# A change to a kernel

A Trainium2 kernel in raw Bass. Each change is traced through the code before it is run; then its result is given, and at the end why.

## The inputs

The reference program's inputs, by name, type and shape:

~~~text
x: float32 [8, 256, 256]
ctx_1024: float32 [8, 256, 256]
L0_attn_Wq: float32 [6, 256, 256]
L0_attn_bq: float32 [6, 256]
L0_attn_Wk: float32 [6, 256, 256]
L0_attn_bk: float32 [6, 256]
L0_attn_Wv: float32 [6, 256, 256]
L0_attn_bv: float32 [6, 256]
L0_attn_Wo: float32 [6, 256, 256]
L0_attn_bo: float32 [6, 256]
L0_attn_g1: float32 [6, 256]
L0_attn_be1: float32 [6, 256]
L0_attn_W1: float32 [6, 256, 1024]
L0_attn_b1: float32 [6, 1024]
L0_attn_W2: float32 [6, 1024, 256]
L0_attn_b2: float32 [6, 256]
L0_attn_g2: float32 [6, 256]
L0_attn_be2: float32 [6, 256]
L0_attn_gf: float32 [256]
L0_attn_bf: float32 [256]
L0_xattn_wq1: float32 [16, 16, 16]
L0_xattn_wk1: float32 [16, 16, 16]
L0_xattn_wq2: float32 [16, 16, 16]
L0_xattn_wk2: float32 [16, 16, 16]
L0_xattn_wv: float32 [16, 16, 16]
L0_xattn_wo: float32 [256, 256]
L0_xattn_gain: float32 []
L0_ffn_cn_w1: float32 [256, 256]
L0_ffn_cn_b1: float32 [256]
L0_ffn_cn_w2: float32 [256, 128]
L0_ffn_cn_b2: float32 [128]
L0_ffn_cn_w3: float32 [128, 64]
L0_ffn_cn_b3: float32 [64]
L0_ffn_cn_w4: float32 [64, 1]
L0_ffn_cn_b4: float32 [1]
L0_ffn_gc_w1: float32 [256, 128]
L0_ffn_gc_b1: float32 [128]
L0_ffn_gc_w2: float32 [128, 64]
L0_ffn_gc_b2: float32 [64]
L0_ffn_gc_w3: float32 [64, 1]
L0_ffn_gc_b3: float32 [1]
L0_ffn_adaptive_range: float32 [1]
~~~

## The kernel

This version passes the check below. Parts that the changes do not touch are left out, as marked.

~~~python
from collections import namedtuple
from contextlib import ExitStack
import concourse.bass as bass
from concourse import mybir
F32 = mybir.dt.float32
F32R = mybir.dt.float32r
ALU = mybir.AluOpType
ACT = mybir.ActivationFunctionType
AX = mybir.AxisListType
P = 128
D = 256
KC = D // P
B, S = 8, 256
T = B * S
TT = 512
NT = T // TT
SB = TT // P
# ... lines 18 to 28 left out
def wait(eng, sem, value):
    if isinstance(value, int) and value <= 0:
        return
    eng.wait_ge(sem, value)
def encoder(nc, ctx, consts, X, dram, inputs, out):
# ... lines 34 to 40 left out
    def sem(name):
        return ctx.enter_context(nc.semaphore("e_" + name))
# ... lines 43 to 52 left out
    names_a = ["Wq", "Wk", "Wv", "Wo"]
# ... lines 54 to 57 left out
    raw_a = sb_att("raw_a", [4, KC, D])
    raw_m = sb_att("raw_m", [KC * DFF])
    xT_hi, xT_lo = sb_att("xT_hi", [KC, TT], F32R), sb_att("xT_lo", [KC, TT], F32R)
    k_hi, k_lo = sb_att("k_hi", [KC, TT], F32R), sb_att("k_lo", [KC, TT], F32R)
    hi = {w: sb_att(w + "_hi", [KC, D], F32R) for w in names_a}
    lo = {w: sb_att(w + "_lo", [KC, D], F32R) for w in names_a}
    qkT = sb_att("qkT", [2 * KC, TT])
# ... lines 65 to 69 left out
    aT, a_nrm = qkT[:, KC:2 * KC, :], ktok[:, :, :, :].rearrange("p b c n -> p b (c n)")
# ... lines 71 to 74 left out
    hi["W1"], lo["W1"] = sb("W1_hi", [KC, DFF], F32R), sb("W1_lo", [KC, DFF], F32R)
    hi["W2"], lo["W2"] = sb("W2_hi", [FC, D], F32R), sb("W2_lo", [FC, D], F32R)
# ... lines 77 to 87 left out
    ps_sc = banks.enter_context(nc.psum_tensor("e_sc", [P, NR, TT], F32))
# ... lines 89 to 94 left out
    raw_qkv_loaded, raw_o_loaded, raw_1_loaded, raw_2_loaded = (
        sem("raw_qkv_loaded"), sem("raw_o_loaded"), sem("raw_1_loaded"), sem("raw_2_loaded"))
    bv_loaded, bo_loaded, ln1_rows_loaded = sem("bv_loaded"), sem("bo_loaded"), sem("ln1_rows_loaded")
    ln2_rows_loaded, rows_summed = sem("ln2_rows_loaded"), sem("rows_summed")
    xT_tr, qk_full, v_full, ktr_full = sem("xT_tr"), sem("qk_full"), sem("v_full"), sem("ktr_full")
    kv_full, sc_full, out_full = sem("kv_full"), sem("sc_full"), sem("out_full")
    wo_full = sem("wo_full")
    yT_tr, h_full, m_full = sem("yT_tr"), sem("h_full"), sem("m_full")
    xT_hi_done, qk_exp, ktok_done, aT_hi_done = sem("xT_hi_done"), sem("qk_exp"), sem("ktok_done"), sem("aT_hi_done")
    yT_hi_done, gelu_done = sem("yT_hi_done"), sem("gelu_done")
    qx_hi_done, k_hi_done = sem("qx_hi_done"), sem("k_hi_done")
    qkv_hi, o_hi, w1_hi, w2_hi = sem("qkv_hi"), sem("o_hi"), sem("w1_hi"), sem("w2_hi")
    xT_lo_done, qk_min, phi_done, qx_lo_done, vx_done = sem("xT_lo_done"), sem("qk_min"), sem("phi_done"), sem("qx_lo_done"), sem("vx_done")
    kv_done, am_done, ob_done, aT_lo_done = sem("kv_done"), sem("am_done"), sem("ob_done"), sem("aT_lo_done")
    norm_step, x_moved = sem("norm_step"), sem("x_moved")
    NORM = 4
    yT_lo_done = sem("yT_lo_done")
    z_done = {i: sem(f"z{i}_done") for i in (1, 2)}
    st_done = {i: sem(f"st{i}_done") for i in (1, 2)}
    mv_done = {i: sem(f"mv{i}_done") for i in (1, 2)}
    ve_done = {i: sem(f"ve{i}_done") for i in (1, 2)}
    xn_done = {i: sem(f"xn{i}_done") for i in (1, 2)}
    ln_done = {i: sem(f"ln{i}_done") for i in (1, 2)}
    qk_bias_set = sem("qk_bias_set")
    attn_set = sem("attn_set")
    rs_done = {i: sem(f"rs{i}_done") for i in (1, 2)}
    LNS = {1: 2, 2: 3}
    LAST_NORMED, LAST_SHIFTED, LAST_USED = (9, 11, 12, 13), (11, 15, 19, 23), 29
# ... lines 123 to 128 stand in the diff
            step(u // NT, u % NT, u, u < L * NT - 1, True, u < L * NT - 2)
    def split3(pe, out, stat, mov, first, last):
        pe.matmul(out, stat[0], mov[0], start=first, stop=False)
        pe.matmul(out, stat[0], mov[1], start=False, stop=False)
        return pe.matmul(out, stat[1], mov[0], start=False, stop=last)
    def blk(s):
        return slice(s * P, (s + 1) * P)
    att.close()
    banks.close()
    own.close()
    nxt = cross_stage(nc, ctx, consts, X, inputs, out)
    final = NT * L - 1
    with nc.Block() as block:
        @block.sync
        def _(sp):
            def load_attn_weights(l, which, done):
                for w in which:
                    sp.dma_start(raw_a[:, names_a.index(w)], dram[w][l, :, :].rearrange("(c p) n -> p c n", p=P)).then_inc(done, 16)
            def load_rows(l, which, rows, done):
                for n in which:
                    sp.dma_start(rows[n][:, :], dram[n][l, :].partition_broadcast(P)).then_inc(done, 16)
            def load_w1(l):
                sp.dma_start(raw_m[:, :].rearrange("p (c n) -> p c n", c=KC),
                             dram["W1"][l, :, :].rearrange("(c p) n -> p c n", p=P)).then_inc(raw_1_loaded, 16)
# ... lines 153 to 157 left out
            load_attn_weights(0, ["Wq", "Wk", "Wv"], raw_qkv_loaded)
            with nc.allow_non_contiguous_dma(reason="biases by partition, once"):
                for j, (n, c) in enumerate((n, c) for n in ("bq", "bk") for c in range(KC)):
# ... lines 161 to 173 left out
            load_rows(0, ["g2", "be2"], rows_m, ln2_rows_loaded)
            def move_x(t):
                wait(sp, xT_lo_done, 2 * t)
                wait(sp, x_moved, MOVED * (t - 1))
                sp.wait_ge(xT_tr, t + 2)
                for i in range(NR):
                    for j in range(NR):
                        sp.dma_start(x_raw[j * RH:(j + 1) * RH, :, blk(i)], x_blocks[i * RH:(i + 1) * RH, :, j, :]).then_inc(x_moved, 16)
            def step(l, q, u, attn, mlp, following):
                more = l < L - 1
                if l > 0 and q == 0:
                    sp.wait_ge(w1_lo, l + 1)
                    sp.wait_ge(w1_lo_rest, l + 1)
                    load_w2(l)
                if following:
                    move_x(u + 2)
                if l > 0 and q == 1:
                    sp.wait_ge(ln_done[2], NT * l)
                    load_rows(l, ["g2", "be2"], rows_m, ln2_rows_loaded)
                if more and q == 1:
                    sp.wait_ge(xbo_done, NT * l + NT)
                    load_rows(l + 1, ["bo"], rows_a, bo_loaded)
                if q < 0:
                    sp.wait_ge(w1_lo, 1)
# ... lines 198 to 204 stand in the diff
                    sp.wait_ge(w2_lo, l + 1)
                    load_w1(l + 1)
                if more and q == NT - 2:
                    sp.wait_ge(vx_done, 2 * (NT * l + NT))
                    load_rows(l + 1, ["bv"], rows_a, bv_loaded)
                if more and q == NT - 1:
                    sp.wait_ge(xb2_done, NT * l + NT)
                    load_rows(l + 1, ["g1", "be1"], rows_a, ln1_rows_loaded)
                    load_rows(l + 1, ["b2"], rows_m, ln1_rows_loaded)
                if l == L - 1 and q == 1:
                    inputs.load(sp)
            steps(step)
            sp.wait_ge(o_lo, L)
            sp.wait_ge(w2_lo, L)
            nxt.sync(sp)
        @block.tensor
        def _(pe):
            cross = nxt.tensor(pe)
            def mlp_down(s, d, layers):
                if s == 2:
                    pe.wait_ge(z_done[2], SB * d + 1)
                if s == 0:
                    pe.wait_ge(w2_lo, layers)
                for c in range(FC):
                    if s == 0:
                        pe.wait_ge(h_lo_done, FC * d + c + 1)
                    mm = split3(pe, down_bank(s), (h_hi[:, c, blk(s)], h_lo[:, c, blk(s)]),
                                (hi["W2"][:, c, :], lo["W2"][:, c, :]), c == 0, c == FC - 1)
                mm.then_inc(m_full, 1)
            def step(l, q, u, attn, mlp, following):
                t, d = u + 1, u - 1
                la = l + 1 if q == NT - 1 else l
                prev = u > 0
                if q < 0:
                    pe.wait_ge(consts["ready"], consts["count"])
                    pe.wait_ge(x0_loaded, 16)
                    for c in range(KC):
                        for s in range(SB):
                            mm = pe.transpose(ps_tr[c][:, blk(s)], X[:, s, blk(c)], ident[:, :])
                        mm.then_inc(xT_tr, 1)
                def qk(j):
                    w = names_a[j // KC]
                    for c in range(KC):
                        cols = blk(j % KC)
                        mm = split3(pe, qk_bank(j), (hi[w][:, c, cols], lo[w][:, c, cols]),
# ... lines 250 to 265 stand in the diff
                                mm = split3(pe, ps_sc[:, j, (s % 2) * D:(s % 2 + 1) * D],
                                            (xT_hi[:, c, blk(s)], xT_lo[:, c, blk(s)]),
                                            (hi["Wv"][:, c, :], lo["Wv"][:, c, :]), c == 0, c == KC - 1)
                        mm.then_inc(v_full, 1)
                if prev:
                    pe.wait_ge(ob_done, SB * u + SB)
                    mlp_down(0, d, l if q == 0 else l + 1)
                    mlp_down(1, d, None)
                if u == final:
                    pe.wait_ge(z_done[1], SB * NT * L)
                    cross.weights()
                    cross.context(0, cross.early(3))
                if attn:
                    pe.wait_ge(phi_done, 4 * t + 4)
                    for b in range(2):
                        for c in range(KC):
                            mm = pe.transpose(ps_pr[0][:, blk(b * KC + c)], qkT[:, KC + c, blk(2 * b + 1)], ident[:, :])
                    mm.then_inc(ktr_full, 1)
                if prev:
                    mlp_down(2, d, None)
                if attn:
                    pe.wait_ge(ktok_done, t + 1)
                    pe.wait_ge(vx_done, 2 * t + 2)
                    for b in range(2):
# ... lines 290 to 304 left out
                if prev:
                    if not attn:
                        pe.wait_ge(gelu_done, FC * u)
                    mlp_down(3, d, None)
                if u == final:
                    cross.values(0, cross.early(0))
                def mlp_up(m):
                    if m < 2:
                        if m == 1 and prev:
                            pe.wait_ge(z_done[2], SB * d + SB)
                        elif m == 0 and attn:
                            pe.wait_ge(ktok_done, t + 1)
                        elif m == 0:
                            pe.wait_ge(gelu_done, FC * u - 1)
                    else:
                        pe.wait_ge(gelu_done, FC * u + m - 1)
                    if m == 0:
                        pe.wait_ge(w1_lo, l + 1)
                        pe.wait_ge(w1_lo_rest, l + 1)
                        pe.wait_ge(yT_lo_done, 2 * u + 2)
                    for c in range(KC):
                        mm = split3(pe, ps_pr[m % 2][:, :], (hi["W1"][:, c, blk(m)], lo["W1"][:, c, blk(m)]),
                                    (yT_hi[:, c, :], yT_lo[:, c, :]), c == 0, c == KC - 1)
                    mm.then_inc(h_full, 1)
                def scores(s):
                    if s == 0:
                        pe.wait_ge(vx_done, 2 * t + 2)
# ... lines 332 to 340 stand in the diff
                                mm = pe.matmul(ps_sc[:, r, c * 2 * P:(c + 1) * 2 * P], k[rows, c, blk(s)], q2[rows, c, :, blk(s)],
                                               start=(k is k_hi and q2 is qx_hi), stop=(k is k_lo))
                    mm.then_inc(sc_full, 1)
                def out_block(s, g, rows):
                    return ps_tr[s % 2][rows, :].rearrange("p (c j i n) -> p c i j n", c=KC, j=NR, n=RH)[:, g // 2, g % 2]
                def attend(s):
                    if s > 1:
                        pe.wait_ge(ob_done, SB * t + s - 1)
                    elif mlp:
                        pe.wait_ge(yT_lo_done, 2 * u + 2)
                    if s % 2 == 0:
                        pe.wait_ge(kv_done, 2 * t + s // 2 + 1)
                        for g in range(4):
                            for a in range(NR):
                                rows = slice(a * RH, (a + 1) * RH)
                                pe.matmul(out_block(s, g, rows), kv[rows, s // 2, g // 2, g % 2, :], qkT[rows, g // 2, blk(s)],
                                          start=(g == 0), stop=False, skip_group_check=True)
                    for g in range(4):
                        pe.wait_ge(am_done, 2 * (SB * t + s) + g // 2 + 1)
                        for a in range(NR):
                            mm = pe.matmul(out_block(s, g, slice(a * RH, (a + 1) * RH)), vx[:, s, g // 2 * HC + 2 * a + g % 2, :],
                                           am[:, s % 2, g // 2, a, g % 2, :],
                                           start=(s % 2 == 1 and g == 0), stop=(g == 3), skip_group_check=True)
                    mm.then_inc(out_full, 1)
                if attn:
                    scores(0)
                if mlp:
                    mlp_up(0)
                    mlp_up(1)
                if u == final:
                    cross.x1_transpose(0, cross.early(1))
                for s in range(SB):
                    if attn and s + 1 < SB:
                        scores(s + 1)
                    if attn:
                        attend(s)
                    if mlp:
                        mlp_up(2 + s)
                    if u == final and s == 0:
                        cross.queries(0, 0, cross.early(2))
                if mlp:
                    mlp_up(6)
                    mlp_up(7)
                if attn:
# ... lines 385 to 391 stand in the diff
                            pe.wait_ge(gelu_done, FC * u + FC)
                            qk(1)
                        pe.wait_ge(aT_lo_done, 2 * t + s // 2 + 1)
                        for c in range(KC):
                            mm = split3(pe, ps_sc[:, s, 0:D], (aT_hi[:, c, blk(s)], aT_lo[:, c, blk(s)]),
                                        (hi["Wo"][:, c, :], lo["Wo"][:, c, :]), c == 0, c == KC - 1)
                        mm.then_inc(wo_full, 1)
            steps(step)
            cross.queries(0, 1, cross.early(3))
            mlp_down(0, final, L)
            cross.scores(0, 0)
            mlp_down(1, final, L)
            cross.scores(0, 1)
            mlp_down(2, final, L)
            cross.maxima(0)
            cross.scores(1, 0)
            mlp_down(3, final, L)
            cross.scores(1, 1)
            cross.maxima(1)
            cross.scores(2, 0)
            pe.wait_ge(z_done[2], SB * NT * L)
            cross.items()
        @block.scalar
        def _(act):
# ... lines 416 to 423 stand in the diff
                flat = hi[w][:, :, :].rearrange("p c n -> p (c n)")
# ... lines 425 to 432 stand in the diff
                def x_hi(t, c):
                    act.wait_ge(x_moved, MOVED * t)
                    act.activation(xT_hi[:, c, :].rearrange("p (s i n) -> p s i n", s=SB, i=NR),
                                   x_raw[:, c, :].rearrange("p (i s n) -> p s i n", i=NR, s=SB), ACT.Copy).then_inc(xT_hi_done, 1)
                if q < 0:
# ... lines 438 to 443 stand in the diff
                        act.wait_ge(qk_bias_set, 2)
                    col = t // NT * 2 * KC + j
                    act.activation(qkT[:, j, :], qk_bank(j), ACT.Relu, bias=qk_bias[:, col:col + 1], scale=-1.0).then_inc(qk_min, 1)
                def exp(j):
                    act.wait_ge(qk_min, 4 * t + j + 1)
                    act.activation(qkT[:, j, :], qkT[:, j, :], ACT.Exp, scale=-1.0).then_inc(qk_exp, 1)
                def normed(i, n, tile):
                    act.wait_ge(rs_done[i], LNS[i] * n + 2)
                    for s in range(SB):
                        x = X[:, tile * SB + s, :]
                        act.activation(x, x, ACT.Identity, bias=shift[i][:, s:s + 1], scale=rs[i][:, s:s + 1]).then_inc(xn_done[i], 1)
                if attn:
                    act.activation(table[:, :], consts["ident"][:, 0:1], ACT.Exp)
                    for j in range(2 * KC):
                        negative(j)
                        exp(j)
                        if mlp and j == 1:
                            normed(1, u, q)
                elif mlp:
                    normed(1, u, q)
                def gelu(m):
                    act.wait_ge(h_full, FC * u + m + 1)
                    if m >= HR:
                        act.wait_ge(h_lo_done, FC * u + m - HR + 1)
                    act.activation(h_f[:, m % HR, :], ps_pr[m % 2][:, :], ACT.Gelu, bias=h_bias[:, l * FC + m:l * FC + m + 1])
                    act.activation(h_hi[:, m, :], ps_pr[m % 2][:, :], ACT.Gelu, bias=h_bias[:, l * FC + m:l * FC + m + 1]).then_inc(gelu_done, 1)
                def head_pair_hi(c):
                    act.wait_ge(phi_done, 4 * t + c + 1)
                    for p in range(2):
                        act.activation(qx_hi[:, c, p, :], qkT[:, c, :], ACT.Copy, scale=parity[:, p:p + 1]).then_inc(qx_hi_done, 1)
                def key_hi(c):
                    act.wait_ge(phi_done, 4 * t + KC + c + 1)
                    act.activation(k_hi[:, c, :], qkT[:, KC + c, :], ACT.Copy).then_inc(k_hi_done, 1)
                def attn_hi(pair):
# ... lines 478 to 480 left out
                    act.activation(aT_hi[:, :, cols], aT[:, :, cols], ACT.Copy).then_inc(aT_hi_done, 1)
                if attn:
# ... lines 483 to 489 left out
                    act.activation(ktok[:, :, :, :], ps_pr[0][:, :].rearrange("p (b c n) -> p b c n", b=2, c=KC),
                                   ACT.Copy).then_inc(ktok_done, 1)
                if more and q == NT - 2:
                    act.wait_ge(raw_qkv_loaded, 48 * (l + 2))
                    act.wait_ge(v_full, 2 * t + 2)
                    w_qkv(l + 1)
                if q == NT - 1 and attn:
# ... lines 497 to 502 left out
                if mlp:
                    if u == 0:
                        act.wait_ge(rest_loaded, 16 * (1 + FC + KC))
                    for k, c in enumerate((1, 0)):
# ... lines 507 to 522 left out
                for s in range(SB):
# ... lines 524 to 529 left out
                    if s == 1 and u > 0 and attn:
                        normed(2, u - 1, (q - 1) % NT)
                    if following and s in (1, 2):
                        x_hi(t + 1, s - 1)
                    if s == 2 and attn:
# ... lines 535 to 540 left out
                if attn:
                    attn_hi(1)
                if more and q == NT - 1:
                    act.wait_ge(raw_1_loaded, 16 * (l + 2))
                    act.wait_ge(h_full, FC * u + FC)
                    w_m("W1", w1_hi, 0)
                    w_m("W1", w1_hi, 1)
            def last_normed(s):
                def piece():
                    if s == 0:
                        act.wait_ge(rs_done[2], LNS[2] * final + 2)
                    x = X[:, (NT - 1) * SB + s, :]
                    act.activation(x, x, ACT.Identity, bias=shift[2][:, s:s + 1], scale=rs[2][:, s:s + 1]).then_inc(xn_done[2], 1)
                return piece
            steps(step)
            cross.items({N: last_normed(s) for s, N in enumerate(LAST_NORMED)})
        @block.gpsimd
        def _(pool):
            cross = nxt.gpsimd(pool)
            def lo_part(w, raw, n, done):
                flat_hi = hi[w][:, :, :].rearrange("p c n -> p (c n)").bitcast(F32)
                flat_lo = lo[w][:, :, :].rearrange("p c n -> p (c n)")
                for j in range(n):
                    cols = slice(j * TT, (j + 1) * TT)
# ... lines 565 to 574 stand in the diff
            def w_m(w, ready, layer, done, part):
                flat_hi = hi[w][:, :, :].rearrange("p c n -> p (c n)").bitcast(F32)
                flat_lo = lo[w][:, :, :].rearrange("p c n -> p (c n)")
                pool.wait_ge(ready, 2 * layer + part + 1)
                for j in (2 * part, 2 * part + 1):
                    cols = slice(j * TT, (j + 1) * TT)
                    a = pool.tensor_tensor(flat_lo[:, cols], raw_m[:, cols], flat_hi[:, cols], ALU.subtract)
                a.then_inc(done, 1)
            W2_LO = (2, 3, 4, 5)
            def w2_piece(layer, j):
                flat_hi = hi["W2"][:, :, :].rearrange("p c n -> p (c n)").bitcast(F32)
                flat_lo = lo["W2"][:, :, :].rearrange("p c n -> p (c n)")
                cols = slice(j * TT, (j + 1) * TT)
                if j % 2 == 0:
                    pool.wait_ge(w2_hi, 2 * layer + j // 2 + 1)
# ... lines 590 to 596 stand in the diff
                la = l + 1 if q == NT - 1 else l
                l2 = (u + 2) // NT
                more = l < L - 1
                def add_row(tile, row, ready, value, loaded, want, done):
                    pool.wait_ge(loaded, want)
                    pool.wait_ge(ready, value)
                    v = X[:, tile * SB:(tile + 1) * SB, :]
                    pool.tensor_tensor(v, v, row[:, :].unsqueeze(1).broadcast_to([P, SB, D]), ALU.add).then_inc(done, 1)
                if q < 0:
                    add_row(0, rows_a["bo"], xT_tr, 2, bo_loaded, 16, xbo_done)
                if u == final:
                    cross.encoder_scale(0)
                if q == 0 and l > 0:
                    w_m("W1", w1_hi, l, w1_lo, 0)
                if mlp:
                    rsqrt(1, u)
                    if u == final:
                        cross.encoder_add(0)
                    elif u > 1:
                        gained(2, u - 2, (q - 2) % NT)
                    gained(1, u, q)
                    if u == final:
                        cross.x1_norm(0)
                        cross.keys_lo(0)
# ... lines 621 to 627 stand in the diff
                    a.then_inc(k_lo_done, 1)
                if q < 0:
                    w_o(1)
                if q < 0:
# ... lines 632 to 638 stand in the diff
                    if following:
                        add_row((q + 2) % NT, rows_a["bo"], xT_tr, t + 3, bo_loaded, 16 * (l2 + 1), xbo_done)
                    if q == 0:
                        pool.wait_ge(ln1_rows_loaded, 48 * (l + 1))
                        pool.tensor_tensor(rows_a["be1"][:, :], rows_a["be1"][:, :], rows_m["b2"][:, :], ALU.add).then_inc(rows_summed, 1)
                    add_row(q, rows_a["be1"], yT_tr, 2 * u + 2, rows_summed, l + 1, xb2_done)
                    for m in range(FC):
                        if m == 2 and u > 0:
                            rsqrt(2, u - 1)
                        if m in W2_LO and q == 0:
                            w2_piece(l, W2_LO.index(m))
                        pool.wait_ge(gelu_done, FC * u + m + 1)
                        pool.tensor_tensor(h_lo[:, m, :], h_f[:, m % HR, :], h_hi[:, m, :].bitcast(F32),
                                           ALU.subtract).then_inc(h_lo_done, 1)
                    for j in range(len(W2_LO), 4 if q == 0 else 0):
                        w2_piece(l, j)
                if q < 0:
                    add_row(1, rows_a["bo"], xT_tr, 3, bo_loaded, 16, xbo_done)
                if u == final:
                    gained(2, u - 1, (q - 1) % NT)
                    shifted(u - 1, (q - 1) % NT)
            def rsqrt(i, n):
                pool.wait_ge(ve_done[i], 2 * n + 2)
                pool.tensor_tensor(rs[i][:, :], ve[i][:, :], half[:, 0:SB], ALU.pow).then_inc(rs_done[i], 1)
# ... lines 663 to 693 left out
            cross.items({N: last_shifted(s) for s, N in enumerate(LAST_SHIFTED)})
        @block.vector
        def _(dve):
# ... lines 697 to 726 left out
            def step(l, q, u, attn, mlp, following):
# ... lines 728 to 730 left out
                la = l + 1 if q == NT - 1 else l
                more = l < L - 1
                def w1_lo_part(layer):
                    flat_hi = hi["W1"][:, :, :].rearrange("p c n -> p (c n)").bitcast(F32)
                    flat_lo = lo["W1"][:, :, :].rearrange("p c n -> p (c n)")
                    dve.wait_ge(w1_hi, 2 * layer + 2)
                    for j in (2, 3):
                        cols = slice(j * TT, (j + 1) * TT)
                        a = dve.tensor_tensor(flat_lo[:, cols], raw_m[:, cols], flat_hi[:, cols], ALU.subtract)
                    a.then_inc(w1_lo_rest, 1)
                def low(out, bank, part):
                    return dve.tensor_tensor(out, bank, part.bitcast(F32), ALU.subtract)
                def mask(s):
# ... lines 744 to 746 left out
                    for c in range(KC):
                        dve.tensor_tensor(am[:, s % 2, c, :, :, :],
                                          ps_sc[:, :, c * 2 * P:(c + 1) * 2 * P].rearrange("p r (h n) -> p r h n", n=P),
                                          amask[:, :].unsqueeze(1).unsqueeze(1).broadcast_to([P, NR, 2, P]), ALU.mult).then_inc(am_done, 1)
# ... lines 751 to 775 left out
                def attn_lo(pair):
                    cols = slice(2 * P * pair, 2 * P * (pair + 1))
                    dve.wait_ge(aT_hi_done, 2 * t + pair + 1)
                    low(aT_lo[:, :, cols], aT[:, :, cols], aT_hi[:, :, cols]).then_inc(aT_lo_done, 1)
                def phi(j):
                    dve.wait_ge(qk_exp, 4 * t + j + 1)
                    col = t // NT * 2 * KC + j
                    dve.scalar_tensor_tensor(qkT[:, j, :], qk_bank(j), qk_bias1[:, col:col + 1], qkT[:, j, :],
                                             ALU.add, ALU.max).then_inc(phi_done, 1)
                def head_pair_lo(c):
                    for p in range(2):
                        dve.wait_ge(qx_hi_done, 4 * t + 2 * c + p + 1)
                        a = dve.scalar_tensor_tensor(qx_lo[:, c, p, :], qkT[:, c, :], parity[:, p:p + 1],
                                                     qx_hi[:, c, p, :].bitcast(F32), ALU.mult, ALU.subtract)
                    a.then_inc(qx_lo_done, 1)
                def x_transpose(t, tile):
                    if t < NT:
                        dve.wait_ge(rest_loaded, 16 * (1 + FC + KC))
                    else:
                        dve.wait_ge(ln_done[2], t - NT + 1)
                    wait(dve, x_moved, MOVED * (t - 1))
                    dve.transpose(x_blocks[:, :, :, :].rearrange("p c j (s n) -> p s (c j) n", s=SB),
                                  X[:, tile * SB:(tile + 1) * SB, :].rearrange("p s (j n) -> p s j n", n=RH)).then_inc(xT_tr, 1)
                def x_lo(t, c):
                    dve.wait_ge(xT_hi_done, 2 * t + c + 1)
                    dve.tensor_tensor(xT_lo[:, c, :].rearrange("p (s i n) -> p s i n", s=SB, i=NR),
                                      x_raw[:, c, :].rearrange("p (i s n) -> p s i n", i=NR, s=SB),
                                      xT_hi[:, c, :].bitcast(F32).rearrange("p (s i n) -> p s i n", s=SB, i=NR),
                                      ALU.subtract).then_inc(xT_lo_done, 1)
                if q < 0:
# ... lines 806 to 811 stand in the diff
                        phi(j)
                if q == 0 and l > 0:
                    w1_lo_part(l)
                if attn:
                    for j in range(KC, 2 * KC):
                        phi(j)
                if u == final:
                    residual(2, 0, d, last, m_full, xb2_done)
                if u == final:
                    cross.sets()
                if attn:
                    if q < 0 or q == NT - 1:
                        dve.wait_ge(bv_loaded, 16 * (la + 1))
                    for j in range(2):
                        dve.wait_ge(v_full, 2 * t + j + 1)
                        dve.tensor_tensor(
                            vx[:, 2 * j:2 * j + 2, :, 0:DH], ps_sc[:, j, :].rearrange("p (s h d) -> p s h d", s=2, d=DH),
                            rows_a["bv"][:, :].rearrange("p (h d) -> p h d", d=DH).unsqueeze(1).broadcast_to([P, 2, H, DH]),
                            ALU.add).then_inc(vx_done, 1)
                if prev and u < final:
                    residual(2, 0, d, last, m_full, xb2_done)
                if attn:
                    head_pair_lo(0)
                if prev:
                    residual(2, 1, d, last, m_full, xb2_done)
                if attn:
                    head_pair_lo(1)
                if u == final:
                    cross.x1_stats(0)
# ... lines 841 to 847 stand in the diff
                        dve.wait_ge(kv_full, 2 * t + b + 1)
                        dve.tensor_tensor(kv[:, b, :, :, 0:HX],
                                          ps_sc[:, KV_BANK[b], 0:KC * 2 * HX].rearrange("p (c h d) -> p c h d", c=KC, d=HX),
                                          parity[:, :].unsqueeze(1).unsqueeze(3).broadcast_to([P, KC, 2, HX]), ALU.mult).then_inc(kv_done, 1)
                if mlp:
                    for k, c in enumerate((1, 0)):
                        dve.wait_ge(yT_hi_done, 2 * u + k + 1)
                        dve.scalar_tensor_tensor(yT_lo[:, c, :], ps_tr[c][:, :], be1_columns[:, l * KC + c:l * KC + c + 1],
                                                 yT_hi[:, c, :].bitcast(F32), ALU.add, ALU.subtract).then_inc(yT_lo_done, 1)
                if prev:
                    for s in range(SB - 1):
                        spread(2, s, d, last)
# ... lines 860 to 865 stand in the diff
                if attn:
                    mask(1)
                    to_tokens(0)
                    mask(2)
                    to_tokens(1)
# ... lines 871 to 883 stand in the diff
                    attn_lo(0)
                    denominators(1)
# ... lines 886 to 891 stand in the diff
                    cross.x1_transposed(0, cross.early(1))
                    cross.queries_hi(0, 0, cross.early(2))
                    cross.queries_lo(0, 0, cross.early(2))
                if attn:
                    attn_lo(1)
                if u == final - 1:
                    dve.wait_ge(ln_done[2], final - 2)
                    cross.encoder_stats(0)
                    cross.blocks()
                if attn:
                    spread(1, 0, t, ta)
                    spread(1, 1, t, ta)
                    residual(1, 2, t, ta, wo_full, xbo_done)
                    spread(1, 2, t, ta)
                    residual(1, 3, t, ta, wo_full, xbo_done)
                    spread(1, 3, t, ta)
                    moments(1, t)
            steps(step)
            cross.queries_hi(0, 1, cross.early(3))
            cross.queries_lo(0, 1, cross.early(3))
            cross.encoder_stats(1)
            for s in range(SB):
                cross.maxima(s // 2, s % 2)
                residual(2, s, final, NT - 1, m_full, xb2_done)
# ... lines 916 to 923 left out
class CrossInputs:
# ... lines 925 to 927 left out
        def sem(name):
            return ctx.enter_context(nc.semaphore("x_" + name))
# ... lines 930 to 946 left out
    def load(self, sp):
        for i, w in enumerate(self.names_w):
# ... lines 949 to 958 left out
def cross_stage(nc, ctx, consts, X, inputs, out):
# ... lines 960 to 966 left out
    def sem(name):
        return ctx.enter_context(nc.semaphore("x_" + name))
# ... lines 969 to 1005 left out
    k_hi, k_lo = sb_gone("k_hi", [KC, S], F32R), sb_gone("k_lo", [KC, S], F32R)
# ... lines 1007 to 1031 left out
    k_lo_done, k_stored, ks_loaded = sem("k_lo_done"), sem("k_stored"), sem("ks_loaded")
# ... lines 1033 to 1057 left out
    def sync(sp):
# ... lines 1059 to 1068 left out
        def store_keys_hi(e):
            sp.wait_ge(cT_done, 2 * e + 2)
            sp.dma_start(key_rows[e, 0].rearrange("c p n -> p c n"), k_hi[:, :, :].bitcast(F32)).then_inc(k_stored, 16)
        def store_keys_lo(e):
            sp.wait_ge(k_lo_done, e + 1)
            sp.dma_start(key_rows[e, 1].rearrange("c p n -> p c n"), k_lo[:, :, :].bitcast(F32)).then_inc(k_stored, 16)
# ... lines 1075 to 1081 left out
        def stack_keys(e, c, parts=PARTS):
# ... lines 1083 to 1089 left out
            for t, _, low in parts:
                sp.dma_start(ks[e % 2][part_rows(t), pairs, :].bitcast(F32),
                             key_rows[e, low, c].rearrange("(r p) n -> p r n", p=2 * DH)).then_inc(ks_loaded, 16)
# ... lines 1093 to 1098 left out
        def stack_queries(e, c, parts=PARTS):
# ... lines 1100 to 1108 left out
            for t, low, _ in parts:
                sp.dma_start(qs[e % 2][part_rows(t), pairs, :, :].rearrange("p r k n -> p r (k n)").bitcast(F32),
                             query_rows[e, low, c].rearrange("(r p) m -> p r m", p=2 * DH)).then_inc(qs_loaded, 16)
# ... lines 1112 to 1170 left out
    def tensor(pe):
# ... lines 1172 to 1225 left out
        def scores(N, pair):
# ... lines 1227 to 1235 left out
            elif N > 0:
# ... lines 1237 to 1276 left out
        def side(N):
# ... lines 1278 to 1297 left out
            if before and n == 5:
                if b + 2 < B:
                    pe.wait_ge(cT_done, 2 * (b + 2) + 1)
                elif after:
# ... lines 1302 to 1354 left out
    def scalar(act):
        ffn = follow.scalar(act)
        def weights():
            act.wait_ge(prep_full, 1)
            act.activation(wqk[:, :, :, :].rearrange("p k c n -> p (k c n)"), early(0), ACT.Copy, scale=DH ** -0.5).then_inc(prep_copied, 1)
            act.wait_ge(prep_full, 2)
            act.activation(wv[:, :, :].rearrange("p c n -> p (c n)"), early(1)[:, 0:KC * P], ACT.Copy).then_inc(prep_copied, 1)
            act.wait_ge(prep_full, 3)
            act.activation(woT[:, :, :].rearrange("p c n -> p (c n)"), early(2), ACT.Copy, scale=DH ** 0.5).then_inc(prep_copied, 1)
        def copy(out, src, ready, value, done):
            act.wait_ge(ready, value)
            act.activation(out, src, ACT.Copy).then_inc(done, 1)
        def context_rows(e, bank):
            wait(act, k_lo_done, e)
            copy(cT[:, :, :].rearrange("p c n -> p (c n)"), bank, c_tr, e + 1, cT_done)
        def keys_hi(e):
            wait(act, k_stored, 32 * e)
            copy(k_hi[:, :, :], cT[:, :, :], cT_done, 2 * e + 1, cT_done)
# ... lines 1373 to 1442 left out
    def gpsimd(pool):
# ... lines 1444 to 1481 left out
        def keys_lo(e):
            pool.wait_ge(cT_done, 2 * e + 2)
            wait(pool, k_stored, 32 * e)
            pool.tensor_tensor(k_lo[:, :, :], cT[:, :, :], k_hi[:, :, :].bitcast(F32), ALU.subtract).then_inc(k_lo_done, 1)
# ... lines 1486 to 1570 left out
    def vector(dve):
# ... lines 1572 to 1592 left out
        def queries_lo(e, c, bank):
            n = KC * e + c
            dve.wait_ge(q_hi_done, n + 1)
            dve.tensor_tensor(q_lo[:, c, :], bank, q_hi[:, c, :].bitcast(F32), ALU.subtract).then_inc(q_lo_done, 1)
# ... lines 1597 to 1704 left out
def feed_forward(nc, ctx, consts, X, dram, out, x_ready, x_steps):
# ... lines 1706 to 1708 left out
    def sem(name):
        return ctx.enter_context(nc.semaphore("f_" + name))
# ... lines 1711 to 1790 left out
    def tensor(pe):
# ... lines 1792 to 1880 left out
        def changes_back(k):
            pe.wait_ge(r_done[k], CYCLES + 1)
            for s in range(SB):
                for c, (m, unit) in enumerate(((m0, ident), (m1, neg_ident))):
# ... lines 1885 to 1920 left out
    def scalar(act):
# ... lines 1922 to 1946 left out
        def rows_in(k, bank):
            act.wait_ge(x_tr, 2 * k + 1)
            act.activation(R0[:, 0, tokens(k)], bank, ACT.Copy).then_inc(x_copied, 1)
# ... lines 1950 to 2035 left out
    def vector(dve):
# ... lines 2037 to 2043 left out
        def rows_half(part):
            k = NT - 1
            dve.wait_ge(x_tr, 2 * k + part + 1)
            for c, done in ((0, x_copied), (1, r_done[k])):
# ... lines 2048 to 2051 left out
                elif c == 1:
# ... lines 2053 to 2098 left out
        def update(stage, i):
# ... lines 2100 to 2108 left out
            dve.tensor_tensor(new[:, 1, tokens(k)], old[:, 1, tokens(k)], m1[:, i, :], ALU.subtract).then_inc(r_done[k], 1)
# ... lines 2110 to 2170 left out
_NAMES.update({n: "L0_attn_" + n for n in ("Wq", "bq", "Wk", "bk", "Wv", "bv", "Wo", "bo", "g1", "be1", "W1", "b1",
# ... lines 2172 to 2191 left out
~~~

## The check

Each version is built for the chip and then run in the instruction-level simulator with its race detector on. The run must end, and the outputs must be finite and agree with the reference within bounds. A version can fail by a data race, a semaphore race, a deadlock, NaN or inf, wrong values, a read of memory that it has not written, or a refusal by the build. The simulator fills memory that was never written with NaN and refuses most reads of bytes that still belong to an earlier tile.

## Change 1, to the kernel above

~~~diff
--- before.py
+++ after.py
@@ -123,6 +123,7 @@
     k_lo_done, xbo_done, xb2_done, h_lo_done = sem("k_lo_done"), sem("xbo_done"), sem("xb2_done"), sem("h_lo_done")
     qkv_lo, o_lo, w1_lo, w2_lo = sem("qkv_lo"), sem("o_lo"), sem("w1_lo"), sem("w2_lo")
     w1_lo_rest = sem("w1_lo_rest")
+    first_wq_lo = sem("first_wq_lo")
     def steps(step):
         step(0, -1, -1, True, False, True)
         for u in range(L * NT):
@@ -198,7 +199,9 @@
                     sp.wait_ge(w1_lo_rest, 1)
                     load_w2(0)
                 if more and q == 0:
-                    sp.wait_ge(qkv_lo, l + 1)
+                    if l == 0:
+                        sp.wait_ge(first_wq_lo, 1)
+                    sp.wait_ge(qkv_lo, 3 * l + 2)
                     load_attn_weights(l + 1, ["Wq", "Wk", "Wv"], raw_qkv_loaded)
                     sp.wait_ge(o_lo, l + 1)
                     load_attn_weights(l + 1, ["Wo"], raw_o_loaded)
@@ -250,16 +253,23 @@
                                     (xT_hi[:, c, :], xT_lo[:, c, :]), c == 0, c == KC - 1)
                     mm.then_inc(qk_full, 1)
                 if attn:
-                    pe.wait_ge(qkv_lo, la + 1)
+                    if q < 0:
+                        pe.wait_ge(first_wq_lo, 1)
+                    else:
+                        pe.wait_ge(qkv_lo, 3 * la + 2)
                     pe.wait_ge(xT_lo_done, 2 * t + 2)
                     if u <= 0:
                         wait(pe, ktok_done, t)
                         qk(0)
                         qk(1)
+                    if q < 0:
+                        pe.wait_ge(qkv_lo, 1)
                     for j in range(KC, 2 * KC):
                         if mlp:
                             pe.wait_ge(z_done[1], SB * (t - 1) + j + 1)
                         qk(j)
+                    if q < 0:
+                        pe.wait_ge(qkv_lo, 2)
                     for j in range(2):
                         for s in (2 * j, 2 * j + 1):
                             for c in range(KC):
@@ -332,9 +342,11 @@
                         pe.wait_ge(kv_done, 2 * t + 2)
                         pe.wait_ge(qx_lo_done, 2 * t + 2)
                         pe.wait_ge(k_lo_done, t + 1)
-                    else:
+                    elif q >= 0:
                         pe.wait_ge(am_done, 2 * (SB * t + s))
                     for c in range(KC):
+                        if q < 0 and s > 0:
+                            pe.wait_ge(am_done, 2 * (SB * t + s - 1) + c + 1)
                         for k, q2 in ((k_hi, qx_hi), (k_hi, qx_lo), (k_lo, qx_hi)):
                             for r in range(NR):
                                 rows = slice(r * RH, (r + 1) * RH)
@@ -385,7 +397,7 @@
                     pe.wait_ge(o_lo, la + 1)
                     for s in range(SB):
                         if following and mlp and s == 2:
-                            pe.wait_ge(qkv_lo, (t + 1) // NT + 1)
+                            pe.wait_ge(qkv_lo, 3 * ((t + 1) // NT) + 2)
                             pe.wait_ge(xT_lo_done, 2 * t + 4)
                             pe.wait_ge(gelu_done, FC * u + FC - 1)
                             qk(0)
@@ -416,8 +428,7 @@
             cross = nxt.scalar(act)
             def w_qkv(l):
                 for j, w in enumerate(names_a[:3]):
-                    a = act.activation(hi[w][:, :, :], raw_a[:, j], ACT.Copy)
-                a.then_inc(qkv_hi, 1)
+                    act.activation(hi[w][:, :, :], raw_a[:, j], ACT.Copy).then_inc(qkv_hi, 1)
             def w_o(l):
                 act.activation(hi["Wo"][:, :, :], raw_a[:, 3], ACT.Copy).then_inc(o_hi, 1)
             def w_m(w, done, part):
@@ -425,8 +436,6 @@
                 for j in (2 * part, 2 * part + 1):
                     a = act.activation(flat[:, j * TT:(j + 1) * TT], raw_m[:, j * TT:(j + 1) * TT], ACT.Copy)
                 a.then_inc(done, 1)
-            act.wait_ge(raw_qkv_loaded, 48)
-            w_qkv(0)
             def step(l, q, u, attn, mlp, following):
                 t = u + 1
                 more = l < L - 1
@@ -438,6 +447,9 @@
                     for c in range(KC):
                         act.wait_ge(xT_tr, c + 1)
                         act.activation(xT_hi[:, c, :], ps_tr[c][:, :], ACT.Copy).then_inc(xT_hi_done, 1)
+                    act.wait_ge(raw_qkv_loaded, 48)
+                    for j, w in enumerate(names_a[:3]):
+                        act.activation(hi[w][:, :, :], raw_a[:, j], ACT.Copy).then_inc(qkv_hi, 1)
                 def negative(j):
                     act.wait_ge(qk_full, 4 * t + j + 1)
                     if j == 0 and q < 0:
@@ -565,10 +577,10 @@
                     a = pool.tensor_tensor(flat_lo[:, cols], raw[:, cols], flat_hi[:, cols], ALU.subtract)
                 if done is not None:
                     a.then_inc(done, 1)
-            def w_qkv(value):
-                pool.wait_ge(qkv_hi, value)
+            def w_qkv(layer):
                 for j, w in enumerate(names_a[:3]):
-                    lo_part(w, raw_a[:, j].rearrange("p c n -> p (c n)"), 1, qkv_lo if j == 2 else None)
+                    pool.wait_ge(qkv_hi, 3 * layer + j + 1)
+                    lo_part(w, raw_a[:, j].rearrange("p c n -> p (c n)"), 1, qkv_lo)
             def w_o(value):
                 pool.wait_ge(o_hi, value)
                 lo_part("Wo", raw_a[:, 3].rearrange("p c n -> p (c n)"), 1, o_lo)
@@ -590,7 +602,9 @@
                 a = pool.tensor_tensor(flat_lo[:, cols], raw_m[:, cols], flat_hi[:, cols], ALU.subtract)
                 if j == 3:
                     a.then_inc(w2_lo, 1)
-            w_qkv(1)
+            for j in (1, 2):
+                pool.wait_ge(qkv_hi, j + 1)
+                lo_part(names_a[j], raw_a[:, j].rearrange("p c n -> p (c n)"), 1, qkv_lo)
             def step(l, q, u, attn, mlp, following):
                 t = u + 1
                 ta = (q + 1) % NT
@@ -621,7 +635,7 @@
                         gained(2, u - 2, (q - 2) % NT)
                     if u > 1:
                         shifted(u - 2, (q - 2) % NT)
-                if attn:
+                if attn and q >= 0:
                     for c in range(KC):
                         pool.wait_ge(k_hi_done, 2 * t + c + 1)
                         a = pool.tensor_tensor(k_lo[:, c, :], qkT[:, KC + c, :], k_hi[:, c, :].bitcast(F32), ALU.subtract)
@@ -632,7 +646,7 @@
                     w_m("W1", w1_hi, l, w1_lo, 0)
                     w_m("W1", w1_hi, l, w1_lo_rest, 1)
                 if more and q == NT - 2:
-                    w_qkv(l + 2)
+                    w_qkv(l + 1)
                 if attn and q == NT - 1:
                     w_o(l + 2)
                 if mlp:
@@ -806,6 +820,8 @@
                     for c in range(KC):
                         dve.wait_ge(xT_hi_done, c + 1)
                         low(xT_lo[:, c, :], ps_tr[c][:, :], xT_hi[:, c, :]).then_inc(xT_lo_done, 1)
+                    dve.wait_ge(qkv_hi, 1)
+                    dve.tensor_tensor(lo["Wq"][:, :, :], raw_a[:, 0], hi["Wq"][:, :, :].bitcast(F32), ALU.subtract).then_inc(first_wq_lo, 1)
                 last = (q - 1) % NT
                 if attn:
                     for j in range(KC):
@@ -841,7 +857,12 @@
                     cross.value_weights()
                 if prev:
                     residual(2, 2, d, last, m_full, xb2_done)
-                if following:
+                if q < 0:
+                    for c in range(KC):
+                        dve.wait_ge(k_hi_done, 2 * t + c + 1)
+                        a = low(k_lo[:, c, :], qkT[:, KC + c, :], k_hi[:, c, :])
+                    a.then_inc(k_lo_done, 1)
+                elif following:
                     x_transpose(t + 1, (q + 2) % NT)
                 if attn:
                     for b in range(2):
@@ -860,6 +881,8 @@
                     residual(2, 3, d, last, m_full, xb2_done)
                 if attn:
                     mask(0)
+                if q < 0:
+                    x_transpose(t + 1, (q + 2) % NT)
                 if prev:
                     spread(2, 3, d, last)
                     moments(2, d)
@@ -871,13 +894,13 @@
                     denominators(0)
                     mask(3)
                     reciprocals(0)
-                if following:
+                if following and q >= 0:
                     x_lo(t + 1, 0)
                 if attn:
                     divide(0)
                     to_tokens(2)
                     to_features(0)
-                if following:
+                if following and q >= 0:
                     x_lo(t + 1, 1)
                 if attn:
                     to_tokens(3)
@@ -886,6 +909,10 @@
                     reciprocals(1)
                     divide(1)
                     to_features(1)
+                if q < 0:
+                    x_lo(t + 1, 0)
+                    x_lo(t + 1, 1)
+                if attn:
                     residual(1, 0, t, ta, wo_full, xbo_done)
                     residual(1, 1, t, ta, wo_full, xbo_done)
                 if u == final:
~~~

### Trace

1. Hunks in order.
 - New semaphore `first_wq_lo`.
 - SP at `q == 0`: waits `first_wq_lo` (layer 0) and `qkv_lo` at `3 * l + 2` before reloading `raw_a`.
 - PE before `qk`: the single wait is split three ways for `q < 0`, otherwise `3 * la + 2`.
 - PE `scores`: for `q < 0`, `s > 0`, a wait on `am_done` per half `c` replaces the whole-tile wait.
 - PE prefetch of `qk(0)`: new `qkv_lo` value.
 - ACT: `qkv_hi` counts 3 per layer; the layer-0 casts move after the `xT_hi` copies.
 - Pool: `w_qkv(layer)` increments `qkv_lo` per matrix; layer 0 does only j = 1, 2; `k_lo` is skipped for `q < 0`.
 - DVE: computes `lo["Wq"]` and the first `k_lo`; `x_transpose` moves behind `mask(0)`; both `x_lo` move behind `to_features(1)`.

2. Constants: NT = 2048/512 = 4, SB = 4, KC = 2. `ps_sc` is `[P, NR, TT]` F32, indexed `ps_sc[:, s, 0:D]` for s up to 3, so NR is at least 4. Each index r is 512 fp32, 2 KiB, one bank.

3. `qkv_hi`: layer 0 raises it to 1, 2, 3; layer 1 to 4, 5, 6. Pool in `w_qkv(1)` waits `3 * layer + j + 1` = 4, 5, 6. The call is now `w_qkv(l + 1)` at `q == NT - 2`, so layer = 1 when l = 0. These agree.

4. `qkv_lo`: layer 0 gives 2 (j = 1, 2), layer 1 gives 5, layer l gives 3l + 2. PE at u = 3 has la = 1 and waits 5. The prefetch at u = 2 has t + 1 = 4, 4 // 4 = 1, and also waits 5. SP at l = 1 waits 5. All printed waits match.

5. Does PE read weights before they exist in the first step? `qk(0)`, `qk(1)` follow `first_wq_lo`, which DVE raises after `dve.wait_ge(qkv_hi, 1)`, so both `hi["Wq"]` and `lo["Wq"]` are written. `Wk` follows `qkv_lo` 1, whose producer waited `qkv_hi` 2; `Wv` follows 2, whose producer waited 3. Closed.

6. Could `raw_a` be overwritten while DVE reads slot 0? SP's `sp.wait_ge(first_wq_lo, 1)` precedes the layer-1 load, and the Pool reads of slots 1, 2 are covered by `qkv_lo` 2. Later, Pool overwrites `lo["Wq"]` after `qkv_hi` 4, which ACT reaches after `v_full` `2 * t + 2`; PE's reads of the old value are before that.

7. Does moving the ACT casts make a cycle? They follow `xT_tr` 1 and 2, which PE raises from `X` and `ident`, without weights. DVE waits `xT_hi_done`, then `qkv_hi` 1. PE waits both results. No printed wait goes back.

8. First `k_lo` on DVE: it waits `k_hi_done` 1, 2; `key_hi` waits `phi_done` 3, 4, issued earlier on DVE. The exact order on ACT is in left-out lines 483 to 489. `k_lo_done` becomes 1 from DVE; Pool's increment at t = 1, the second, waits `k_hi_done` 3, which follows `phi_done` 7, from a later DVE instruction. VectorE's queue is strict FIFO, so the two increments are ordered. Operands `qkT`, `k_hi`, `k_lo` are all SBUF, legal for the engine.

9. `x_transpose(1, 1)` now stands behind `mask(0)`. `mask(0)` needs `scores(0)`, which needs `kv_done` 2, `qx_lo_done` 2, `k_lo_done` 1 and `vx_done` 2. None of these depends on `xT_tr` 3. SP sits in `move_x(1)` until `xT_tr` 3, then moves; ACT's `x_hi(1, 0)` follows `x_moved`. DVE's `x_lo(1, 0)` waits `xT_hi_done` 3 after `to_features(1)`, with no later DVE result needed. `residual(1, 0)` needs `wo_full` 1, for which `attn_lo(0)` has already run. No deadlock is seen.

10. `scores` in the first step, t = 0. Before, s = 1 waited `am_done` 2, both halves of `mask(0)`. Now for c = 0 the wait is `2 * 0 + 0 + 1` = 1, and for c = 1 it is 2. By bytes: c = 0 writes `ps_sc[:, r, 0:256]`, which the first `dve.tensor_tensor` of `mask(0)` has read. So the same elements are safe. At s = 3, c = 0 waits 5 and c = 1 waits 6, again byte-safe.

11. Is it safe by bank? The second instruction of `mask(0)` reads `ps_sc[:, :, 256:512]`, all partitions, all banks r. Columns 0:256 and 256:512 of one r lie in the same 2 KiB bank. After the first instruction raises `am_done` to 1, DVE goes straight to its c = 1 instruction. PE, with `mlp` false at `q < 0`, has issued `scores(0)` and stands at exactly `pe.wait_ge(am_done, 1)`. It then issues matmuls into `ps_sc[:, r, 0:256]`.

12. What orders those two? The read raises `am_done` to 2, awaited only before PE's c = 1 group. Nothing stands between PE's c = 0 writes and DVE's c = 1 read. The Trainium skill's page on PSUM says TensorE writing and VectorE reading the same bank and quadrant at once raises `PSUM_COLLISION`, even for disjoint columns, and that guarding must be by bank × quadrant. DVE reads all 128 partitions, so different quadrants do not help.

13. Is accumulation also hurt? `start` for c = 0 clears bits over the bank, not data; the old c = 1 scores stay readable, and the new c = 1 group starts with its own `start`. Values alone would be right; the fault is the unordered bank access, repeated at s = 2 (wait 3) and s = 3 (wait 5).

14. Does another wait close it? `attend(0)` waits `am_done` 2, but stands after `scores(1)`. `sc_full` 2 is raised by the last c = 1 matmul, and orders only `mask(1)`. The removed wait `2 * (SB * t + s)` was the one which kept PE off the bank, and the new `elif q >= 0` drops it for this step.

15. Weighing: the renumbered counts, the moved casts, `k_lo` and `x_lo` all close on the printed lines. The half-wise `am_done` wait lets PE write four banks while DVE still reads them, in the first step and on the natural schedule. The forecast is a PSUM bank conflict reported as a data race. The remaining doubt is whether the detector counts disjoint columns of one bank.

Verdict before the run: it fails with a data race (chance of passing: 30 in 100).

### Result

The version failed with a data race.

~~~text
PsumBankConflict: PSUM bank conflict (core 0): PE WRITE(e_sc) and the earlier DVE READ(e_sc) both use PSUM bank 4, partitions 0-31, and nothing orders them: the earlier instruction is DVE instruction #27 and engine PE is only synchronized with DVE instructions through #26.
Prior Instruction I-20981 : DVE TensorTensor out=[dt.float32@e_am_set+1024:[[4096, 128], [1, 1024]]] in=[dt.float32@e_sc_set+256:[[2048, 128], [512, 4], [1, 256]], dt.float32@c_amask_set:[[128, 128], [0, 4], [0, 2], [1, 128]]] op=AluOpType.mult  update:S[e_am_done]++1
Current Instruction I-1348 :  PE Matmult wait:S[e_am_done]>=1 out=[dt.float32@e_sc_set:[[2048, 128], [1, 256]]] in=[dt.float32r@e_qx_hi_set+128:[[2048, 32], [512, 2], [1, 128]], dt.float32r@e_k_hi_set+128:[[1024, 32], [1, 128]]] start_tensor_calc=True stop_tensor_calc=False tile_size=(32, 128) tile_position=(0, 0) 
~~~

## Trying a fix

Steps 11 and 12 found it. DVE #27 is the c = 1 half of `mask(0)`, reading `e_sc_set+256`; PE I-1348 opens `scores(1)`, c = 0, behind `e_am_done` >= 1, which covers only #26. Both use bank 4. PE must await both halves, `2 * (SB * t + s)`, before c = 0.

~~~diff
--- before.py
+++ after.py
@@ -343,9 +343,7 @@
                         pe.wait_ge(qx_lo_done, 2 * t + 2)
                         pe.wait_ge(k_lo_done, t + 1)
-                    elif q >= 0:
+                    else:
                         pe.wait_ge(am_done, 2 * (SB * t + s))
                     for c in range(KC):
-                        if q < 0 and s > 0:
-                            pe.wait_ge(am_done, 2 * (SB * t + s - 1) + c + 1)
                         for k, q2 in ((k_hi, qx_hi), (k_hi, qx_lo), (k_lo, qx_hi)):
                             for r in range(NR):
~~~

With t = 0 the waits become 2, 4 and 6, so both reads of each mask precede the next scores in all banks. No cycle arises: `mask(0)` needs only `scores(0)`, and `x_transpose` stands after it without holding it. The split weight counts, the `k_lo` handover to Pool and the late `x_lo` close on the printed lines. The remaining risk is a second fault in left-out lines that this early stop hid. Chance of passing: 86 in 100.

The patched version passed the check.

The run confirms that the patched wait closes the reported conflict and that no second fault appears in the simulator; the patched version was not run on a chip. The patch cures the fault and gives up only the half-wise start of `scores` in the first step: matmuls for `c` = 0 can no longer overlap the second half of the previous mask. The other hunks passed together with it, and no run tested one alone.

## Why change 1 failed

The deciding rule is in the Trainium skill's PSUM page and in the message: engines must be kept apart by bank and quadrant, not by address. Before the change, the `else` branch's wait for both halves of the previous mask protected these lines in every step.

A chip could go wrong where the two accesses overlap in time: the skill page describes colliding reads as mostly returning wrong data.

The trace in hindsight. The forecast was right. Steps 11 and 12 decided it, moving the question from bytes to banks. Recounted, the waits at `c` = 0 for s = 1, 2, 3 are 1, 3, 5, as the trace has them.

Step 8 left the ACT order open because of left-out lines, and step 14's claim that `sc_full` 2 orders `mask(1)` rests on the left-out head of `mask`, as does the statement in the try that `mask(0)` needs only `scores(0)`. The calls of `key_hi` are left out too, so step 15 and the try go too far in saying that the `k_lo` handover closes on the printed lines. The result settles step 15's doubt: the detector does count disjoint columns of one bank. The repeats at s = 2 and s = 3 were not reached past the first report. The trace named no second fault, and the patched version showed none.

To carry over. When a wait before a PSUM access is split into finer pieces, check that each piece still covers the other engine's earlier accesses, reads and writes alike, to every bank and quadrant that the next access touches: column halves that share a 2 KiB bank and a quadrant do not keep two engines apart.
